# A change to a kernel

A Trainium2 kernel in Tile for eight cores. Each change is traced through the code before it is run; then its result is given, and at the end why.

## The inputs

From the reference program:

~~~python
kernel_name = 'mk_adj_preln_d2_adj_r2_9f16a1'
~~~

The reference program's inputs, by name, type and shape, before any split over the cores:

~~~text
x: bfloat16 [2048, 512]
adj: bfloat16 [2048, 2048]
L0_gnn_W_seq: bfloat16 [512, 512]
L0_gnn_a1: bfloat16 [32]
L0_gnn_a2: bfloat16 [32]
L0_gnn_W_out: bfloat16 [512, 512]
L0_gnn_b_out: bfloat16 [512]
L1_gnn_W_q: bfloat16 [512, 512]
L1_gnn_b_q: bfloat16 [512]
L1_gnn_W_k: bfloat16 [512, 512]
L1_gnn_b_k: bfloat16 [512]
L1_gnn_W_v: bfloat16 [512, 512]
L1_gnn_b_v: bfloat16 [512]
~~~

## The kernel

This version passes the check below.

~~~python
from contextlib import ExitStack
from concourse import bass, mybir
from concourse.libnrt import (
    PhysicalAddress,
    get_dma_mask_from_physical,
    logical_to_physical_core_id,
)
BF = mybir.dt.bfloat16
F32 = mybir.dt.float32
A = mybir.AluOpType
AF = mybir.ActivationFunctionType
AX = mybir.AxisListType
ET = mybir.EngineType
GROUPS = [list(range(8))]
POOL = [ET.Pool]
N, D, H = 2048, 512, 16
P = 128
F0 = 56
F2 = 132
BOUND = 15.0
BIG = 226304.0
SECOND = (0, 1, 4, 5, 7)
def input_shard_spec():
    return {
        "x": (("core_a", "core_b", "hbm"), None),
        "adj": (("core_a", "core_b"), None),
    }
def _peer(arm, rank):
    ph = logical_to_physical_core_id(
        arm.logical - arm.logical % 8 + rank, arm.node_id_4, trn_type="TRN2"
    )
    return PhysicalAddress.from_phys(ph), ph
def _send(cc, arm, rank, out, in_, sem=0):
    pa, ph = _peer(arm, rank)
    cc.remote_dma(
        out,
        in_,
        remote_sem=cc.sems[sem],
        pid=pa.pnc,
        routing_id=pa.rid,
        dma_engine_mask=get_dma_mask_from_physical(arm.pa.phys, ph),
    )
def _incoming(arm, rank):
    _, ph = _peer(arm, rank)
    return bin(get_dma_mask_from_physical(ph, arm.pa.phys)).count("1")
def kernel(tc, ins, outs):
    nc = tc.nc
    out = outs[0]
    x_d, adj_d = ins["x"], ins["adj"]
    pid = nc.vector.partition_id()
    pair_of = nc.vector.snap(pid // 2)
    members = (nc.vector.snap(pid % 2), nc.vector.snap(1 - pid % 2))
    spid = nc.sync.partition_id()
    halves = (nc.sync.snap(spid % 2), nc.sync.snap(1 - spid % 2))
    with ExitStack() as ctx:
        cst = ctx.enter_context(tc.sbuf_pool(name="cst", bufs=1))
        sm = ctx.enter_context(tc.sbuf_pool(name="sm", bufs=1))
        early = ExitStack()
        ep = early.enter_context(tc.sbuf_pool(name="early", bufs=1))
        def ct(shape, dt, name):
            return cst.tile(shape, dt, name=name)
        def et(shape, dt, name):
            return ep.tile(shape, dt, name=name)
        def st(shape, dt, name):
            return sm.tile(shape, dt, name=name)
        ps = ctx.enter_context(tc.psum_pool(name="ps", bufs=1))
        def pair():
            return ps.tile([P, 2, 512], F32, name="xt", bufs=4)
        def blocks(tile):
            return tile[:].rearrange("p a f -> p (a f)").bitcast(BF).rearrange("p (s c) -> p s c", c=P)
        def single():
            return pair()[:, 0]
        x = ct([P, 2, D], BF, "x")
        nc.sync.dma_start(out=x[:], in_=x_d[:, :].rearrange("(t p) d -> p t d", p=P))
        wseq = et([P, 4, D], BF, "wseq")
        nc.sync.dma_start(out=wseq[:], in_=ins["L0_gnn_W_seq"][:, :].rearrange("(k p) d -> p k d", p=P))
        arow = st([P, 2, 32], BF, "arow")
        nc.scalar.dma_start(out=arow[:, 0], in_=ins["L0_gnn_a1"][:].partition_broadcast(P))
        nc.scalar.dma_start(out=arow[:, 1], in_=ins["L0_gnn_a2"][:].partition_broadcast(P))
        m = et([P, 4, N], BF, "m")
        adjv = adj_d[:, :].rearrange("(a t p) j -> t p a j", t=2, p=P)
        for t in range(4):
            nc.sync.dma_start(out=m[:, t], in_=adjv[t % 2, :, bass.ds(halves[t // 2], 1)].squeeze(1))
        nc.scalar.preload_act_table_set("natural_log_exp_and_others")
        warm = et([P, 512], BF, "warm")
        nc.vector.memset(warm[:], 0.0)
        ident = ct([P, P], BF, "ident")
        nc.gpsimd.memset(ident[:], 0.0)
        nc.gpsimd.affine_select(
            out=ident[:], in_=ident[:], compare_op=A.not_equal, fill=1.0, base=0,
            pattern=[[-1, P]], channel_multiplier=1,
        )
        blkm = st([P, 4, H], BF, "blkm")
        nc.gpsimd.memset(blkm[:], 1.0)
        nc.gpsimd.affine_select(
            out=blkm[:], in_=blkm[:], compare_op=A.is_ge, fill=0.0, base=0,
            pattern=[[128, 4], [-32, H]], channel_multiplier=1,
        )
        nc.gpsimd.affine_select(
            out=blkm[:], in_=blkm[:], compare_op=A.is_ge, fill=0.0, base=31,
            pattern=[[-128, 4], [32, H]], channel_multiplier=-1,
        )
        eps = ct([P, 1], F32, "eps")
        nc.gpsimd.memset(eps[:], 1e-5)
        ones = ct([1, P], BF, "ones")
        nc.gpsimd.memset(ones[:], 1.0)
        sel = ct([8, 8, P], BF, "sel")
        nc.gpsimd.tensor_copy(out=sel[:], in_=ident[0:8, 0:8].unsqueeze(2).to_broadcast([8, 8, P]))
        def ln_stats(src, tag):
            s6 = st([P, 6], F32, "s6" + tag)
            mv = st([P, 2], F32, "mv" + tag)
            nc.vector.bn_stats(out=s6[:], in_=src)
            nc.vector.bn_aggr(out=mv[:], in_=s6[:])
            rstd = st([P, 1], F32, "rstd" + tag)
            nc.scalar.activation(rstd[:], mv[:, 1:2], AF.Ln, bias=eps[:])
            nc.scalar.activation(rstd[:], rstd[:], AF.Exp, scale=-0.5)
            return mv, rstd
        def ln_apply(dst, src, mv, rstd):
            nc.vector.tensor_scalar(
                out=dst, in0=src, scalar1=mv[:, 0:1], scalar2=rstd[:], op0=A.subtract, op1=A.mult
            )
        order = ctx.enter_context(tc.manual_schedule(engines={ET.PE, ET.Activation, ET.DVE}))
        h0 = et([P, 2, D], BF, "h0")
        h0T = et([P, 4, 256], BF, "h0T")
        wT = et([P, 4, D], BF, "wT")
        wa = et([P, 4, 32], BF, "wa")
        p0 = et([P, 4, 2, F0], BF, "p0")
        p1 = [et([P, 4, 2, 256], BF, f"p1{t}") for t in range(2)]
        p2 = [et([P, 4, 2, F2], BF, f"p2{t}") for t in range(2)]
        ev0 = et([P, 8, F0], BF, "ev0")
        ev1 = [et([P, 8, 256], BF, f"ev1{t}") for t in range(2)]
        ev2 = [et([P, 8, F2], BF, f"ev2{t}") for t in range(2)]
        mT = [et([P, 8, D], BF, f"mT{t}") for t in range(2)]
        fill = ct([P, 2, 2, 8, P], BF, "fill")
        live = st([P, 2], F32, "live")
        rb = et([P, 8, 512], BF, "rb")
        dg = [et([P, 4, 2, 64], BF, f"dg{g}") for g in range(2)]
        nu = et([P, 16, 2, 2], F32, "nu")
        aqk = ct([P, 4, D], BF, "aqk")
        wb = ct([P, 4], F32, "wb")
        wvT = ct([P, 4, D], BF, "wvT")
        deg = st([P, 4], F32, "deg")
        emp = st([P, 4], F32, "emp")
        junk = et([P, N // 2], BF, "junk")
        def mask_count(it):
            nc.scalar.activation(
                junk[:], m[:, it].bitcast(mybir.dt.int32), AF.Copy, accum_out=deg[:, it : it + 1]
            )
        def mask_fix(it):
            nc.vector.tensor_scalar(
                out=emp[:, it : it + 1], in0=deg[:, it : it + 1], scalar1=0.0, scalar2=None, op0=A.is_equal
            )
            nc.vector.tensor_scalar(
                out=m[:, it], in0=m[:, it], scalar1=emp[:, it : it + 1], scalar2=None, op0=A.max
            )
        def mask_T(it, halves=(0, 1), busy=0):
            two = pair()
            for k in range(busy):
                nc.tensor.matmul(two[:, 0], lhsT=warm[:, :P], rhs=warm[:], start=True, stop=True)
            pt = blocks(two)
            for half in halves:
                for s in range(8):
                    nc.tensor.transpose(
                        pt[:, half * 8 + s], m[:, it, (2 * s + half) * P : (2 * s + half + 1) * P], ident[:]
                    )
            def evac(copy):
                for half in halves:
                    copy(out=mT[half][:, :, it * P : (it + 1) * P], in_=pt[:, half * 8 : half * 8 + 8])
            return evac
        def act_copy(out, in_):
            nc.scalar.copy(out, in_)
        ctx_a = ExitStack()
        pwarm = single()
        for k in range(8):
            nc.tensor.matmul(pwarm, lhsT=warm[:, :P], rhs=warm[:], start=True, stop=True)
        i32 = st([P, 2, 32], BF, "i32")
        id64 = st([P, 64], BF, "id64")
        a12 = st([P, 2], F32, "a12")
        am = st([P, 2, 32], BF, "am")
        ablk = st([P, 4, 2, H], BF, "ablk")
        nc.vector.tensor_tensor(out=id64[:], in0=ident[:, 0:64], in1=ident[:, 64:128], op=A.add)
        nc.vector.tensor_tensor(out=i32[:, 0], in0=id64[:, 0:32], in1=id64[:, 32:64], op=A.add)
        lnr = [ln_stats(x[:, t], f"a{t}") for t in range(2)]
        for t in range(2):
            ln_apply(h0[:, t], x[:, t], *lnr[t])
        def wT_block(c, act):
            pt = blocks(pair())
            for k in range(4):
                nc.tensor.transpose(pt[:, k], wseq[:, k, c * P : (c + 1) * P], ident[:])
            dst = wT[:, c].rearrange("p (k i) -> p k i", k=4)
            if act:
                nc.scalar.copy(dst, pt[:, :4])
            else:
                nc.vector.tensor_copy(out=dst, in_=pt[:, :4])
        def h0T_block(t):
            pt = blocks(pair())
            for k in range(4):
                nc.tensor.transpose(pt[:, k], h0[:, t, k * P : (k + 1) * P], ident[:])
            nc.vector.tensor_scalar(
                out=h0T[:, :, t * P : (t + 1) * P], in0=pt[:, :4], scalar1=0.0, scalar2=None, op0=A.max
            )
        wT_block(0, True)
        h0T_block(0)
        nc.vector.tensor_tensor(
            out=am[:], in0=arow[:], in1=i32[:, 0:1].to_broadcast([P, 2, 32]), op=A.mult
        )
        nc.vector.tensor_reduce(out=a12[:], in_=am[:], op=A.add, axis=AX.X)
        for a in range(2):
            nc.vector.tensor_scalar(
                out=ablk[:, :, a], in0=blkm[:], scalar1=a12[:, a : a + 1], scalar2=None, op0=A.mult
            )
        wT_block(1, True)
        wT_block(2, True)
        h0T_block(1)
        wT_block(3, False)
        mask_count(0)
        scr = st([P, 2], BF, "scr")
        for a in range(2):
            nc.vector.tensor_copy(
                out=scr[:, a : a + 1],
                in_=ident[:, 0:8].rearrange("p (g a) -> p g a", a=2)[:, bass.ds(pair_of, 1), bass.ds(members[a], 1)]
                .squeeze(1),
            )
        pw = single()
        for k in range(4):
            for c in range(4):
                nc.tensor.matmul(
                    pw[:, k * 32 : k * 32 + 32], lhsT=wT[:, c, k * P : (k + 1) * P],
                    rhs=ablk[:, c].rearrange("p a h -> p (a h)"), start=c == 0, stop=c == 3,
                )
        nc.scalar.copy(wa[:].rearrange("p k c -> p (k c)"), pw[:, :P])
        psq = [pair(), pair()]
        def seq(t):
            for k in range(4):
                nc.tensor.matmul(
                    psq[t][:, 0], lhsT=h0T[:, k, t * P : (t + 1) * P], rhs=wseq[:, k], start=k == 0, stop=k == 3
                )
        pss = single()[:, :64].rearrange("p (t a g h) -> p t a g h", t=2, a=2, g=2)
        for t in range(2):
            for k in range(4):
                nc.tensor.matmul(
                    pss[:, t].rearrange("p a g h -> p (a g h)"), lhsT=h0T[:, k, t * P : (t + 1) * P],
                    rhs=wa[:, k], start=k == 0, stop=k == 3,
                )
        seq(0)
        seq(1)
        sc = st([P, 2, 2, 2, 8], F32, "sc")
        nc.vector.tensor_scalar(
            out=sc[:].rearrange("p t a g h -> p (t a g h)"), in0=pss.rearrange("p t a g h -> p (t a g h)"),
            scalar1=16.0, scalar2=-16.0, op0=A.min, op1=A.max,
        )
        sml = p0[:, 0, :, 0:48].rearrange("p g (t c) -> p t g c", t=2)
        nc.scalar.activation(sml[:, :, :, 0:8], sc[:, :, 1], AF.Exp)
        nc.scalar.activation(sml[:, :, :, 8:16], sc[:, :, 1], AF.Exp, scale=-0.8)
        nc.scalar.activation(sml[:, :, :, 16:24], sc[:, :, 0], AF.Exp, scale=0.8)
        sh = sc[:].rearrange("p t a g (c b) -> p t a g c b", b=4)
        for t in range(2):
            nc.scalar.activation(
                p2[t][:, 0, :, 128:132].rearrange("p g (a b) -> p g a b", a=2), sh[:, t, 1, :, :, 0:2], AF.Exp, scale=0.2
            )
        smx = st([P, 1], F32, "smx")
        nc.vector.tensor_reduce(
            out=smx[:], in_=pss.rearrange("p t a g h -> p (t a g h)"), op=A.max, axis=AX.X,
            apply_absolute_value=True,
        )
        nc.vector.tensor_copy(out=p0[:, 0, :, 48:56], in_=smx[:].unsqueeze(2).to_broadcast([P, 2, 8]))
        nc.vector.tensor_copy(out=p0[:, 1:4], in_=p0[:, 0:1].to_broadcast([P, 3, 2, F0]))
        mask_fix(0)
        def payload(t):
            nc.vector.tensor_tensor(
                out=p1[t][:, 0].rearrange("p g (h d) -> p g h d", d=32),
                in0=psq[t][:, 0].rearrange("p (g h d) -> p g h d", g=2, d=32),
                in1=sml[:, t, :, 0:8].unsqueeze(3).to_broadcast([P, 2, 8, 32]),
                op=A.mult,
            )
            nc.gpsimd.tensor_tensor(
                out=p2[t][:, 0, :, 0:128].rearrange("p g (c e d) -> p g c e d", c=2, d=32),
                in0=p1[t][:, 0].rearrange("p g (c e d) -> p g c e d", c=2, d=32)[:, :, :, 0:2],
                in1=sml[:, t, :, 8:16].rearrange("p g (c e) -> p g c e", c=2)[:, :, :, 0:2]
                .unsqueeze(4).to_broadcast([P, 2, 2, 2, 32]),
                op=A.mult,
            )
            nc.gpsimd.tensor_copy(out=p2[t][:, 1:4], in_=p2[t][:, 0:1].to_broadcast([P, 3, 2, F2]))
        def payload_copies(t):
            for q in range(1, 4):
                nc.vector.tensor_copy(out=p1[t][:, q], in_=p1[t][:, 0])
        payload(0)
        payload_copies(0)
        for it in range(1, 4):
            mask_count(it)
        mask_fix(1)
        mask_fix(2)
        turned = [mask_T(it, busy=4 * it) for it in range(2)]
        turned[0](act_copy)
        sends = (p0, p1[0], p2[0], p1[1], p2[1])
        evs = (ev0, ev1[0], ev2[0], ev1[1], ev2[1])
        cc = ctx_a.enter_context(tc.collective(replica_groups=GROUPS, shared_outs=[b[:] for b in evs], sems=5))
        def exchange(i):
            return cc.remote_dma_broadcast_einops(
                evs[i][:], sends[i][:].rearrange("p q g f -> p (q g) f"), remote_sem=cc.sems[i],
                rearrange="R p S f -> S p R f",
            )
        incs = [exchange(i) for i in range(3)]
        for i in range(3):
            cc.wait_inc(cc.sems[i], incs[i], acquire=[evs[i][:]])
        rp = st([P, 4, 8], BF, "rp")
        evr = ev0[:, :, 0:48].rearrange("p (g a) (t c) -> p g a t c", t=2, a=2)
        for a in range(2):
            nc.vector.tensor_copy(
                out=rp[:, 2 * a : 2 * a + 2], in_=evr[:, bass.ds(pair_of, 1), bass.ds(members[a], 1), :, 16:24].squeeze(1).squeeze(1),
            )
        rpv = rp[:].rearrange("p i (c e) -> p i c e", e=4)
        for g in range(2):
            nc.gpsimd.tensor_tensor(
                out=dg[g][:],
                in0=id64[:].unsqueeze(1).unsqueeze(1).to_broadcast([P, 4, 2, 64]),
                in1=rpv[:, :, g, 0:2].unsqueeze(3).to_broadcast([P, 4, 2, 64]),
                op=A.mult,
            )
            if g == 0:
                for t in range(2):
                    nc.gpsimd.tensor_scalar(
                        out=nu[:, t * 8 : t * 8 + 8],
                        in0=ev0[:, :, 8 + 24 * t : 16 + 24 * t].rearrange("p r (c e) -> p r c e", e=4)[:, :, :, 0:2],
                        scalar1=-1.0, scalar2=None, op0=A.mult,
                    )
        flag = st([1, 1], mybir.dt.int32, "flag")
        top = st([1, 1], F32, "top")
        nc.gpsimd.tensor_reduce(out=top[:], in_=ev0[:, :, 48:49].rearrange("p r o -> p (r o)"), op=A.max, axis=AX.XYZWC)
        nc.gpsimd.tensor_scalar(out=flag[:], in0=top[:], scalar1=BOUND, scalar2=None, op0=A.is_gt)
        prt = blocks(pair())
        for it in range(4):
            nc.tensor.transpose(prt[0:8, it], rp[:, it], ident[:])
        turned.append(mask_T(2))
        mask_fix(3)
        rT = st([8, 512], BF, "rT")
        nc.vector.tensor_copy(out=rT[:].rearrange("p (a i) -> p a i", a=4), in_=prt[0:8, :4])
        payload(1)
        turned[1](act_copy)
        turned[2](nc.vector.tensor_copy)
        turned += [mask_T(3, (half,)) for half in range(2)]
        turned[3](act_copy)
        turned[4](nc.vector.tensor_copy)
        payload_copies(1)
        incs += [exchange(i) for i in range(3, 5)]
        for i in range(3, 5):
            cc.wait_inc(cc.sems[i], incs[i], acquire=[evs[i][:]])
        ctx_a.close()
        def r_rows(heads, dve=()):
            pr = pair()
            for i, h in enumerate(heads):
                nc.tensor.matmul(pr[:, i], lhsT=sel[:, h], rhs=rT[:], start=True, stop=True)
            for i, h in enumerate(heads):
                if h in dve:
                    nc.vector.tensor_copy(out=rb[:, h], in_=pr[:, i])
                else:
                    nc.scalar.copy(rb[:, h], pr[:, i])
        gate = lambda cell: nc.gpsimd.tensor_copy(out=cell, in_=ev1[1][0:1, 0, 0:1])
        def wload(key):
            w = ct([P, 4, D], BF, key)
            gate(w[0:1, 0, 0:1])
            nc.sync.dma_start(out=w[:], in_=ins[key][:, :].rearrange("(k p) d -> p k d", p=P))
            return w
        wq = wload("L1_gnn_W_q")
        wk = wload("L1_gnn_W_k")
        bq = ct([P, 4], BF, "bq")
        nc.sync.dma_start(out=bq[:], in_=ins["L1_gnn_b_q"][:].rearrange("(k p) -> p k", p=P))
        wv = wload("L1_gnn_W_v")
        wo = ct([P, 2, 2, D], BF, "wo")
        gate(wo[0:1, 0, 0, 0:1])
        gate(wo[0:1, 1, 0, 0:1])
        wov = ins["L0_gnn_W_out"][:, :].rearrange("(g k p) d -> p g k d", g=2, p=P)
        nc.sync.dma_start(out=wo[:, 0], in_=wov[:, bass.ds(halves[0], 1)].squeeze(1))
        nc.sync.dma_start(out=wo[:, 1], in_=wov[:, bass.ds(halves[1], 1)].squeeze(1))
        bo = ct([1, D], BF, "bo")
        nc.sync.dma_start(out=bo[:], in_=ins["L0_gnn_b_out"][:].unsqueeze(0))
        bv = ct([1, D], BF, "bv")
        nc.sync.dma_start(out=bv[:], in_=ins["L1_gnn_b_v"][:].unsqueeze(0))
        hT = ct([P, 2, 2, 256], BF, "hT")
        steps = [(g, t, k) for g in range(2) for t in range(2) for k in range(4)]
        def kk(n):
            return n % 8
        def act_heads(n):
            return (0, 1) if kk(n) in SECOND else (0,)
        def gcols(t, r, h):
            return ev1[t][:, r, h * 32 : h * 32 + 32]
        with tc.sbuf_pool(name="sbB", bufs=3) as sb:
            xts, prods, acc = {}, {}, {}
            def X(n):
                g, t, k = steps[n]
                for hh in act_heads(n):
                    xt = pair()[:].rearrange("p q (j i c) -> p q j i c", j=2, i=4)
                    xts[n, hh] = xt
                    for jj in range(2):
                        jb = 2 * (2 * k + jj) + t
                        for it in range(4):
                            for q in range(2):
                                nc.tensor.matmul(
                                    xt[:, q, jj, it], lhsT=m[64 * q : 64 * q + 64, it, jb * P : (jb + 1) * P],
                                    rhs=dg[g][64 * q : 64 * q + 64, it, hh], start=True, stop=True,
                                )
            def V(n):
                g, t, k = steps[n]
                slot = t * 8 + 2 * k
                pr = {}
                for hh in act_heads(n):
                    pa = sb.tile([P, 2, 512], BF, name=f"pa{hh}")
                    for jj in range(2):
                        nc.scalar.activation(
                            pa[:, jj].rearrange("p (i q c) -> p q i c", q=2, c=64), xts.get((n, hh))[:, :, jj],
                            AF.Relu, bias=nu[:, slot + jj, g, hh : hh + 1],
                        )
                    pr[hh] = pa
                vh = [h for h in (1, 2) if h not in act_heads(n)]
                if kk(n) == 7:
                    vh.append(3)
                ucol = lambda jj, hh: ev0[:, 2 * k + jj, 8 + 24 * t + g * 4 + hh : 9 + 24 * t + g * 4 + hh]
                if 3 not in vh:
                    t3 = sb.tile([P, 2, 512], BF, name="t3", bufs=2)
                    p3 = sb.tile([P, 2, 512], BF, name="p3")
                    for jj in range(2):
                        nc.vector.tensor_scalar(
                            out=t3[:, jj], in0=rb[:, g * 4 + 3], scalar1=ucol(jj, 3), scalar2=None, op0=A.max
                        )
                    for jj in range(2):
                        nc.gpsimd.tensor_tensor(out=p3[:, jj], in0=t3[:, jj], in1=mT[t][:, 2 * k + jj], op=A.mult)
                    pr[3] = p3
                nv = len(vh)
                tt = sb.tile([P, 2, 2, 512], BF, name="tt", bufs=2)
                pp = sb.tile([P, 2, 2, 512], BF, name="pp")
                for i, hh in enumerate(vh):
                    for jj in range(2):
                        nc.vector.tensor_scalar(
                            out=tt[:, i, jj], in0=rb[:, g * 4 + hh], scalar1=ucol(jj, hh), scalar2=None, op0=A.max
                        )
                nc.vector.tensor_tensor(
                    out=pp[:, :nv], in0=tt[:, :nv],
                    in1=mT[t][:, 2 * k : 2 * k + 2].unsqueeze(1).to_broadcast([P, nv, 2, 512]), op=A.mult,
                )
                for i, hh in enumerate(vh):
                    pr[hh] = pp[:, i]
                prods[n] = pr
            def open_sums(g):
                banks = pair()
                acc[g] = (banks[:, 0], banks[:, 1])
            def LIN(n):
                g, t, k = steps[n]
                num, den = acc[g]
                first = kk(n) == 0
                for jj in range(2):
                    r = 2 * k + jj
                    mv = mT[t][:, r]
                    for hh in act_heads(n):
                        hx = 2 * g + hh
                        nc.tensor.matmul(
                            num[hh * 32 : hh * 32 + 32], lhsT=ev2[t][:, r, hx * 32 : hx * 32 + 32], rhs=mv,
                            start=first and jj == 0, stop=False,
                        )
                    for hh in act_heads(n):
                        hx = 2 * g + hh
                        c = (hh + 2) % 4 * 32
                        nc.tensor.matmul(
                            den[c : c + 32], lhsT=ev2[t][:, r, 128 + hx : 129 + hx].to_broadcast([P, 32]), rhs=mv,
                            start=first and jj == 0, stop=False,
                        )
            def NUM(n):
                g, t, k = steps[n]
                num, den = acc[g]
                pr = prods.pop(n)
                lead = 2
                for jj in range(2):
                    r = 2 * k + jj
                    last = kk(n) == 7 and jj == 1
                    for hh in range(4):
                        first = kk(n) == 0 and jj == 0 and hh >= lead
                        nc.tensor.matmul(
                            num[hh * 32 : hh * 32 + 32], lhsT=gcols(t, r, g * 4 + hh), rhs=pr[hh][:, jj],
                            start=first, stop=last,
                        )
                    for hh in range(4):
                        first = kk(n) == 0 and jj == 0 and hh >= lead
                        c = (hh + 2) % 4 * 32
                        b = 24 * t + g * 4 + hh
                        nc.tensor.matmul(
                            den[c : c + 32], lhsT=ev0[:, r, b : b + 1].to_broadcast([P, 32]), rhs=pr[hh][:, jj],
                            start=first, stop=last,
                        )
            recs = {}
            def RECIP(g, cols):
                den = acc[g][1]
                if g not in recs:
                    recs[g] = sb.tile([P, 512], F32, name="rec", bufs=2)
                rec = recs[g]
                nc.scalar.activation(rec[0:64, cols], den[64:128, cols], AF.Ln)
                nc.scalar.activation(rec[64:128, cols], den[0:64, cols], AF.Ln)
                nc.scalar.activation(rec[:, cols], rec[:, cols], AF.Exp, scale=-1.0)
            def NORM(g, a):
                cols = slice(a * 256, a * 256 + 256)
                nc.vector.tensor_tensor(out=hT[:, a, g], in0=acc[g][0][:, cols], in1=recs[g][:, cols], op=A.mult)
            r_rows((3, 2))
            X(0)
            open_sums(0)
            for n in range(16):
                V(n)
                if n == 0:
                    X(1)
                    LIN(0)
                elif kk(n) == 0:
                    NUM(n - 1)
                    RECIP(0, slice(0, 512))
                    X(n + 1)
                    open_sums(1)
                    LIN(n)
                else:
                    if n == 9:
                        NORM(0, 0)
                        NORM(0, 1)
                    LIN(n)
                    NUM(n - 1)
                    if n < 15:
                        X(n + 1)
                    if n in (1, 2, 3):
                        r_rows(((1,), (6, 7), (5,))[n - 1])
            nc.vector.tensor_scalar(
                out=live[:], in0=deg[:, 0:2],
                scalar1=0.0, scalar2=1.0 / float(D) ** 0.5, op0=A.is_gt, op1=A.mult,
            )
            for t in range(2):
                nc.vector.tensor_scalar(
                    out=fill[:, t].rearrange("p s r c -> p r s c"),
                    in0=m[:, t].rearrange("p (r s c) -> p r s c", s=2, c=P),
                    scalar1=1.0, scalar2=BIG, op0=A.subtract, op1=A.mult,
                )
            unsafe = nc.values_load(flag[:], min_val=0, max_val=1)
            NUM(15)
            for a in (1, 0):
                RECIP(1, slice(a * 256, a * 256 + 256))
                NORM(1, a)
        with tc.If(unsafe > 0), tc.sbuf_pool(name="guard", bufs=1, reuse_waits="tile") as gp:
            vr = gp.tile([P, 16, 8, 64], BF, name="vr")
            vo = h0[:].rearrange("p t (a f) -> p (t a) f", a=2)
            w = gp.tile([P, 8, 512], F32, name="w")
            z = gp.tile([P, 8, 512], F32, name="z")
            prob = rb[:]
            s2row = gp.tile([P, N], F32, name="s2row")
            rows = gp.tile([P, 2, 512], F32, name="rows")
            diag = gp.tile([P, 16, P], F32, name="diag")
            one = gp.tile([P, P], F32, name="one")
            ib = gp.tile([P, 16, 8], F32, name="ib")
            s2 = gp.tile([P, 8, 2, 8], F32, name="s2")
            s1 = gp.tile([P, 4, 8], F32, name="s1")
            far = gp.tile([P, 4], F32, name="far")
            sm1 = gp.tile([P, 2, 4], F32, name="sm1")
            rden = gp.tile([32, 512], F32, name="rden")
            nc.gpsimd.memset(one[:], 1.0)
            nc.gpsimd.memset(vr[:], 1.0)
            for it in range(4):
                nc.gpsimd.tensor_scalar(
                    out=m[:, it], in0=m[:, it], scalar1=1.0, scalar2=65536.0, op0=A.subtract, op1=A.mult
                )
            for t in range(2):
                sl = slice(8 * t, 8 * t + 8)
                nc.vector.reciprocal(out=ib[:, sl], in_=ev0[:, :, 24 * t : 24 * t + 8])
                nc.vector.tensor_tensor(
                    out=vr[:, sl, :, 0:32], in0=ev1[t][:].rearrange("p r (h d) -> p r h d", d=32),
                    in1=ib[:, sl].unsqueeze(3).to_broadcast([P, 8, 8, 32]), op=A.mult,
                )
                for a in range(2):
                    nc.vector.tensor_copy(
                        out=vo[:, 2 * a + t].rearrange("p (h d) -> p h d", d=32),
                        in_=vr[:, sl].rearrange("p (q b) h f -> p q b h f", b=2)[:, bass.ds(pair_of, 1), bass.ds(members[a], 1)]
                        .squeeze(1).squeeze(1)[:, :, 0:32],
                    )
            part = z[:].rearrange("p r (h d) -> p (r h) d", d=32)
            for k, src, dst, a in (
                (64, vr[:, 0:8, :, 0:32], s2[:, :, 0], 1), (64, vr[:, 8:16, :, 0:32], s2[:, :, 1], 1),
                (32, vo.rearrange("p i (h d) -> p i h d", d=32), s1[:], 0),
            ):
                nc.vector.tensor_tensor(
                    out=part[:, :k].rearrange("p (r h) d -> p r h d", h=8), in0=src,
                    in1=arow[:, a].unsqueeze(1).unsqueeze(1).to_broadcast([P, k // 8, 8, 32]), op=A.mult,
                )
                nc.vector.tensor_reduce(out=dst, in_=part[:, :k].rearrange("p (r h) d -> p r h d", h=8), op=A.add, axis=AX.X)
            def spread(dst, col, n):
                nc.gpsimd.tensor_tensor(
                    out=diag[:, :n], in0=ident[:].unsqueeze(1).to_broadcast([P, n, P]),
                    in1=col.unsqueeze(2).to_broadcast([P, n, P]), op=A.mult,
                )
                for q in range(0, n // 4, 2):
                    two = pair()
                    for c in range(2):
                        nc.tensor.matmul(
                            two[:, c], lhsT=one[:],
                            rhs=diag[:, 4 * (q + c) : 4 * (q + c) + 4].rearrange("p b c -> p (b c)"),
                            start=True, stop=True,
                        )
                    nc.scalar.copy(dst[:, q : q + 2], two[:])
            with tc.For_i(0, 2, 1) as g:
                for hh in range(4):
                    h = bass.ds(g * 4 + hh, 1)
                    spread(s2row[:].rearrange("p (q f) -> p q f", q=4), s2[:].rearrange("p r t h -> p (r t) h")[:, :, h].squeeze(2), 16)
                    for it in range(4):
                        nc.vector.tensor_tensor_reduce(
                            out=z[:, 0:4].rearrange("p a i -> p (a i)"), in0=s2row[:], in1=m[:, it],
                            scale=1.0, scalar=-3.0e38, op0=A.add, op1=A.max, accum_out=far[:, it : it + 1],
                        )
                    nc.vector.tensor_copy(out=sm1[:, 0], in_=s1[:, :, h].squeeze(2))
                    nc.vector.tensor_tensor(out=sm1[:, 1], in0=sm1[:, 0], in1=far[:], op=A.add)
                    nc.vector.scalar_tensor_tensor(
                        out=sm1[:, 1], in0=sm1[:, 1], scalar=0.2, in1=sm1[:, 1], op0=A.mult, op1=A.max
                    )
                    spread(rows[:], sm1[:].rearrange("p a i -> p (a i)"), 8)
                    av = single()[0:64]
                    for t in range(2):
                        nc.vector.tensor_tensor(
                            out=w[:], in0=rows[:, 0:1].to_broadcast([P, 8, 512]),
                            in1=s2[:, :, t, h].to_broadcast([P, 8, 512]), op=A.add,
                        )
                        nc.vector.scalar_tensor_tensor(out=z[:], in0=w[:], scalar=0.2, in1=w[:], op0=A.mult, op1=A.max)
                        nc.vector.tensor_tensor(
                            out=w[:], in0=rows[:, 1:2].to_broadcast([P, 8, 512]), in1=z[:], op=A.subtract
                        )
                        nc.scalar.activation(z[:], w[:], AF.Relu)
                        nc.scalar.activation(w[:], z[:], AF.Exp, scale=-1.0)
                        nc.gpsimd.tensor_tensor(out=prob, in0=w[:], in1=mT[t][:], op=A.mult)
                        for r in range(8):
                            nc.tensor.matmul(
                                av, lhsT=vr[:, 8 * t + r, h].squeeze(1), rhs=prob[:, r],
                                start=t == 0 and r == 0, stop=t == 1 and r == 7,
                            )
                    nc.vector.reciprocal(out=rden[:], in_=av[32:64])
                    nc.vector.tensor_tensor(
                        out=hT[hh * 32 : hh * 32 + 32, :, bass.ds(g, 1)].squeeze(2),
                        in0=av[0:32].rearrange("p (a i) -> p a i", a=2),
                        in1=rden[:].rearrange("p (a i) -> p a i", a=2), op=A.mult,
                    )
        hx = ct([P, 2, 256], BF, "hx")
        ho = hT[:, 0]
        with tc.collective(replica_groups=GROUPS, shared_outs=[hx[:]], sems=2) as cc:
            passed = cc.remote_sem_update_broadcast(cc.sems[1]).ins
            for arm in tc.SwitchCoreId(POOL):
                r = arm.logical % 8
                _send(cc, arm, r ^ 1, hx[:], hT[:, 1])
                cc.wait_inc(cc.sems[0], _incoming(arm, r ^ 1), acquire=[hx[:]])
            cc.wait_inc(cc.sems[1], passed.remote_sem_inc(), acquire=[hx[:]])
        early.close()
        lp = ctx.enter_context(tc.sbuf_pool(name="late", bufs=1, reuse_waits="tile"))
        def lt(shape, dt, name):
            return lp.tile(shape, dt, name=name)
        x1 = lt([P, 2, D], F32, "x1")
        h1 = lt([P, 2, D], BF, "h1")
        e = [lt([P, D], F32, f"e{t}") for t in range(2)]
        y = [lt([P, D], F32, f"y{t}") for t in range(2)]
        h1T = [lt([P, 4, P], BF, f"h1T{t}") for t in range(2)]
        v1 = [lt([P, D], BF, f"v1{t}") for t in range(2)]
        hTa = [lt([P, 8, 4, P], BF, f"hTa{t}") for t in range(2)]
        va = [lt([P, 8, D], BF, f"va{t}") for t in range(2)]
        gath = [lt([P, 7, D // 2], BF, f"gath{i}") for i in range(4)]
        qT = [lt([P, 4, P], BF, f"qT{t}") for t in range(2)]
        zs = [lt([P, 2, 1024], F32, f"zs{t}") for t in range(2)]
        pr1 = [[lt([P, 8, P], BF, f"pr{t}{s}") for s in range(2)] for t in range(2)]
        pT = [[lt([P, 8, P], BF, f"pT{t}{s}") for s in range(2)] for t in range(2)]
        o = [lt([P, D // 2], BF, f"o{i}") for i in range(4)]
        f = [lt([P, D], F32, f"f{t}") for t in range(2)]
        def weights_v():
            pt = blocks(pair())
            for k in range(4):
                for c in range(4):
                    nc.tensor.transpose(pt[:, k * 4 + c], wv[:, c, k * P : (k + 1) * P], ident[:])
            nc.scalar.copy(wvT[:].rearrange("p a (c i) -> p (a c) i", c=4), pt)
        def weights_qk(k):
            pa = pair()
            for a in range(2):
                for q in range(4):
                    nc.tensor.matmul(
                        pa[:, a], lhsT=wq[:, q, (k + a) * P : (k + a + 1) * P], rhs=wk[:, q],
                        start=q == 0, stop=q == 3,
                    )
            return lambda: nc.scalar.copy(aqk[:, k : k + 2], pa[:])
        weights_v()
        weights_qk(0)()
        po = []
        for t in range(2):
            pp = single()
            po.append(pp)
            nc.tensor.matmul(pp, lhsT=ones[:], rhs=bo[:], start=True, stop=False)
            for c in range(2):
                nc.tensor.matmul(pp, lhsT=ho[:, c, t * P : (t + 1) * P], rhs=wo[:, 0, c], start=False, stop=False)
        for t in range(2):
            for c in range(2):
                nc.tensor.matmul(
                    po[t], lhsT=hx[:, c, t * P : (t + 1) * P], rhs=wo[:, 1, c], start=False, stop=c == 1
                )
        evac_qk = weights_qk(2)
        for t in range(2):
            nc.scalar.activation(e[t][:], po[t], AF.Relu, scale=-1.0)
            nc.scalar.activation(e[t][:], e[t][:], AF.Exp, scale=-1.0)
        def res_a(t):
            nc.vector.scalar_tensor_tensor(
                out=y[t][:], in0=po[t], scalar=0.0, in1=x[:, t], op0=A.max, op1=A.add
            )
        def res_b(t):
            nc.vector.scalar_tensor_tensor(
                out=x1[:, t], in0=y[t][:], scalar=-1.0, in1=e[t][:], op0=A.add, op1=A.add
            )
        pb = pair()
        for k in range(4):
            for q in range(4):
                nc.tensor.matmul(
                    pb[:, 0, k : k + 1], lhsT=wk[:, q, k * P : (k + 1) * P], rhs=bq[:, q : q + 1],
                    start=q == 0, stop=q == 3,
                )
        evac_qk()
        res_a(0)
        res_b(0)
        l0 = ln_stats(x1[:, 0], "c0")
        res_a(1)
        ln_apply(h1[:, 0], x1[:, 0], *l0)
        res_b(1)
        def turn_h(t):
            pt = blocks(pair())
            for k in range(4):
                nc.tensor.transpose(pt[:, k], h1[:, t, k * P : (k + 1) * P], ident[:])
            nc.scalar.activation(h1T[t][:], pt[:, :4], AF.Relu)
        def queries(t):
            pq = pair()
            for k in range(4):
                for c in range(4):
                    nc.tensor.matmul(
                        pq[:, 0, k * P : (k + 1) * P], lhsT=aqk[:, c, k * P : (k + 1) * P], rhs=h1T[t][:, c],
                        start=c == 0, stop=c == 3,
                    )
            nc.vector.tensor_tensor(
                out=qT[t][:], in0=pq[:, 0].rearrange("p (k i) -> p k i", k=4),
                in1=wb[:].unsqueeze(2).to_broadcast([P, 4, P]), op=A.add,
            )
        def values():
            for t in range(2):
                pv = single()
                nc.tensor.matmul(pv, lhsT=ones[:], rhs=bv[:], start=True, stop=False)
                for k in range(4):
                    nc.tensor.matmul(pv, lhsT=h1T[t][:, k], rhs=wvT[:, k], start=False, stop=k == 3)
                nc.scalar.copy(v1[t][:], pv)
        turn_h(0)
        nc.vector.tensor_copy(out=wb[:], in_=pb[:, 0, :4])
        l1 = ln_stats(x1[:, 1], "c1")
        ln_apply(h1[:, 1], x1[:, 1], *l1)
        queries(0)
        turn_h(1)
        queries(1)
        mx = [st([P, 2], F32, f"mx{t}") for t in range(2)]
        rs = [st([P, 2], F32, f"rs{t}") for t in range(2)]
        nb = [st([P, 1], F32, f"nb{t}") for t in range(2)]
        ri = [st([P, 1], F32, f"ri{t}") for t in range(2)]
        def scores(t, s):
            z = pair()
            for c in range(2):
                for k in range(4):
                    nc.tensor.matmul(
                        z[:, c].rearrange("p (r i) -> p r i", r=4), lhsT=qT[t][:, k],
                        rhs=hTa[s][:, 4 * c : 4 * c + 4, k], start=k == 0, stop=k == 3,
                    )
            nc.vector.tensor_tensor_reduce(
                out=zs[t][:, s], in0=z[:].rearrange("p c f -> p (c f)"),
                in1=fill[:, t, s].rearrange("p r i -> p (r i)"),
                scale=1.0, scalar=-3.0e38, op0=A.add, op1=A.max, accum_out=mx[t][:, s : s + 1],
            )
        def row_max(t):
            nc.vector.tensor_tensor(out=nb[t][:], in0=mx[t][:, 0:1], in1=mx[t][:, 1:2], op=A.max)
            nc.vector.scalar_tensor_tensor(
                out=nb[t][:], in0=nb[t][:], scalar=-1.0, in1=live[:, t : t + 1], op0=A.mult, op1=A.mult
            )
        def exps(t):
            for s in range(2):
                nc.scalar.activation(
                    pr1[t][s][:].rearrange("p r i -> p (r i)"), zs[t][:, s], AF.Exp,
                    bias=nb[t][:], scale=live[:, t : t + 1], accum_out=rs[t][:, s : s + 1],
                )
        def turn(t, s):
            pt = blocks(pair())
            for j in range(8):
                nc.tensor.transpose(pt[:, j], pr1[t][s][:, j], ident[:])
            nc.vector.tensor_copy(out=pT[t][s][:], in_=pt[:, :8])
        def row_sum(t):
            nc.vector.tensor_tensor(out=ri[t][:], in0=rs[t][:, 0:1], in1=rs[t][:, 1:2], op=A.add)
            nc.vector.reciprocal(out=ri[t][:], in_=ri[t][:])
        def attend(t, s, av, c0, c1):
            for j in range(8):
                nc.tensor.matmul(
                    av, lhsT=pT[t][s][:, j], rhs=va[s][:, j, c0:c1], start=s == 0 and j == 0, stop=s == 1 and j == 7,
                )
        def finish(t, av, c0, c1, dst):
            nc.scalar.activation(f[t][:, c0:c1], av, AF.Relu, scale=ri[t][:])
            nc.vector.tensor_tensor(out=dst, in0=f[t][:, c0:c1], in1=x1[:, t, c0:c1], op=A.add)
        with tc.collective(replica_groups=GROUPS, shared_outs=[b[:] for b in (*hTa, *va)], sems=4) as cc:
            incs = [
                cc.remote_dma_broadcast_einops(
                    hTa[t][:], h1T[t][:], remote_sem=cc.sems[t], repeat="R p k i -> S p R k i"
                )
                for t in range(2)
            ]
            for t in range(2):
                cc.wait_inc(cc.sems[t], incs[t], acquire=[hTa[t][:]])
            scores(0, 0)
            values()
            incs = [
                cc.remote_dma_broadcast_einops(
                    va[t][:], v1[t][:], remote_sem=cc.sems[2 + t], repeat="R p d -> S p R d"
                )
                for t in range(2)
            ]
            for t in range(2):
                cc.wait_inc(cc.sems[2 + t], incs[t], acquire=[va[t][:]])
        scores(0, 1)
        row_max(0)
        exps(0)
        scores(1, 0)
        scores(1, 1)
        turn(0, 0)
        turn(0, 1)
        row_max(1)
        exps(1)
        row_sum(0)
        av0 = [single() for c in range(2)]
        attend(0, 0, av0[0][:, :256], 0, 256)
        attend(0, 0, av0[1][:, :256], 256, 512)
        turn(1, 0)
        turn(1, 1)
        for c in range(2):
            attend(0, 1, av0[c][:, :256], c * 256, c * 256 + 256)
            finish(0, av0[c][:, :256], c * 256, c * 256 + 256, o[c][:])
        row_sum(1)
        for c in range(2):
            av1 = single()
            for s in range(2):
                attend(1, s, av1[:, :256], c * 256, c * 256 + 256)
            finish(1, av1[:, :256], c * 256, c * 256 + 256, o[2 + c][:])
        outv = out[:, :].rearrange("(r t p) d -> p t r d", t=2, p=P)
        with tc.collective(replica_groups=GROUPS, shared_outs=[b[:] for b in gath], sems=4) as cc:
            for i in range(4):
                for arm in tc.SwitchCoreId(POOL):
                    r = arm.logical % 8
                    if r:
                        _send(cc, arm, 0, gath[i][:, r - 1], o[i][:], i)
                    else:
                        if i == 0:
                            cc.wait_entry_barrier(synchronizes=[gath[0][:]])
                        cc.wait_inc(cc.sems[i], sum(_incoming(arm, q) for q in range(1, 8)), acquire=[gath[i][:]])
        for i in range(4):
            c = i % 2 * 256
            with tc.If(spid == 0):
                nc.sync.dma_start(out=outv[:, i // 2, 0, c : c + 256], in_=o[i][:])
                nc.sync.dma_start(out=outv[:, i // 2, 1:8, c : c + 256], in_=gath[i][:])
~~~

## The check

Each version is built for the chip and then run in the instruction-level simulator with its race detector on. The run must end, and the outputs must be finite and agree with the reference within bounds. A version can fail by a data race, a semaphore race, a deadlock, NaN or inf, wrong values, a read of memory that it has not written, or a refusal by the build. The simulator fills memory that was never written with NaN and refuses most reads of bytes that still belong to an earlier tile. Tile gives a tile its slot at its first write; tiles of one tag take their slots in the order in which the code first writes them, while other ready work may be reordered; a deadlock over slots is found when the kernel is built.

## Change 1, to the kernel above

~~~diff
--- before.py
+++ after.py
@@ -17,7 +17,7 @@
 P = 128
 F0 = 56
 F2 = 132
-BOUND = 15.0
+BOUND = 30.0
 BIG = 226304.0
 SECOND = (0, 1, 4, 5, 7)
 def input_shard_spec():
@@ -247,7 +247,7 @@
         sc = st([P, 2, 2, 2, 8], F32, "sc")
         nc.vector.tensor_scalar(
             out=sc[:].rearrange("p t a g h -> p (t a g h)"), in0=pss.rearrange("p t a g h -> p (t a g h)"),
-            scalar1=16.0, scalar2=-16.0, op0=A.min, op1=A.max,
+            scalar1=32.0, scalar2=-32.0, op0=A.min, op1=A.max,
         )
         sml = p0[:, 0, :, 0:48].rearrange("p g (t c) -> p t g c", t=2)
         nc.scalar.activation(sml[:, :, :, 0:8], sc[:, :, 1], AF.Exp)
@@ -346,15 +346,14 @@
         for i in range(3, 5):
             cc.wait_inc(cc.sems[i], incs[i], acquire=[evs[i][:]])
         ctx_a.close()
-        def r_rows(heads, dve=()):
+        def r_rows(heads):
             pr = pair()
             for i, h in enumerate(heads):
                 nc.tensor.matmul(pr[:, i], lhsT=sel[:, h], rhs=rT[:], start=True, stop=True)
-            for i, h in enumerate(heads):
-                if h in dve:
-                    nc.vector.tensor_copy(out=rb[:, h], in_=pr[:, i])
-                else:
+            def evac():
+                for i, h in enumerate(heads):
                     nc.scalar.copy(rb[:, h], pr[:, i])
+            return evac
         gate = lambda cell: nc.gpsimd.tensor_copy(out=cell, in_=ev1[1][0:1, 0, 0:1])
         def wload(key):
             w = ct([P, 4, D], BF, key)
@@ -376,6 +375,21 @@
         nc.sync.dma_start(out=bo[:], in_=ins["L0_gnn_b_out"][:].unsqueeze(0))
         bv = ct([1, D], BF, "bv")
         nc.sync.dma_start(out=bv[:], in_=ins["L1_gnn_b_v"][:].unsqueeze(0))
+        def weights_v():
+            pt = blocks(pair())
+            for k in range(4):
+                for c in range(4):
+                    nc.tensor.transpose(pt[:, k * 4 + c], wv[:, c, k * P : (k + 1) * P], ident[:])
+            return lambda: nc.scalar.copy(wvT[:].rearrange("p a (c i) -> p (a c) i", c=4), pt)
+        def weights_qk(k):
+            pa = pair()
+            for a in range(2):
+                for q in range(4):
+                    nc.tensor.matmul(
+                        pa[:, a], lhsT=wq[:, q, (k + a) * P : (k + a + 1) * P], rhs=wk[:, q],
+                        start=q == 0, stop=q == 3,
+                    )
+            return lambda: nc.scalar.copy(aqk[:, k : k + 2], pa[:])
         hT = ct([P, 2, 2, 256], BF, "hT")
         steps = [(g, t, k) for g in range(2) for t in range(2) for k in range(4)]
         def kk(n):
@@ -497,12 +511,14 @@
             def NORM(g, a):
                 cols = slice(a * 256, a * 256 + 256)
                 nc.vector.tensor_tensor(out=hT[:, a, g], in0=acc[g][0][:, cols], in1=recs[g][:, cols], op=A.mult)
-            r_rows((3, 2))
+            r_rows((3, 2))()
             X(0)
             open_sums(0)
+            r1 = r_rows((1,))
             for n in range(16):
                 V(n)
                 if n == 0:
+                    r1()
                     X(1)
                     LIN(0)
                 elif kk(n) == 0:
@@ -519,8 +535,8 @@
                     NUM(n - 1)
                     if n < 15:
                         X(n + 1)
-                    if n in (1, 2, 3):
-                        r_rows(((1,), (6, 7), (5,))[n - 1])
+                    if n in (2, 3):
+                        r_rows(((6, 7), (5,))[n - 2])()
             nc.vector.tensor_scalar(
                 out=live[:], in0=deg[:, 0:2],
                 scalar1=0.0, scalar2=1.0 / float(D) ** 0.5, op0=A.is_gt, op1=A.mult,
@@ -533,6 +549,7 @@
                 )
             unsafe = nc.values_load(flag[:], min_val=0, max_val=1)
             NUM(15)
+            evac_v, evac_qk = weights_v(), weights_qk(0)
             for a in (1, 0):
                 RECIP(1, slice(a * 256, a * 256 + 256))
                 NORM(1, a)
@@ -581,13 +598,13 @@
                     in1=arow[:, a].unsqueeze(1).unsqueeze(1).to_broadcast([P, k // 8, 8, 32]), op=A.mult,
                 )
                 nc.vector.tensor_reduce(out=dst, in_=part[:, :k].rearrange("p (r h) d -> p r h d", h=8), op=A.add, axis=AX.X)
+            two, av = pair(), single()[0:64]
             def spread(dst, col, n):
                 nc.gpsimd.tensor_tensor(
                     out=diag[:, :n], in0=ident[:].unsqueeze(1).to_broadcast([P, n, P]),
                     in1=col.unsqueeze(2).to_broadcast([P, n, P]), op=A.mult,
                 )
                 for q in range(0, n // 4, 2):
-                    two = pair()
                     for c in range(2):
                         nc.tensor.matmul(
                             two[:, c], lhsT=one[:],
@@ -610,7 +627,6 @@
                         out=sm1[:, 1], in0=sm1[:, 1], scalar=0.2, in1=sm1[:, 1], op0=A.mult, op1=A.max
                     )
                     spread(rows[:], sm1[:].rearrange("p a i -> p (a i)"), 8)
-                    av = single()[0:64]
                     for t in range(2):
                         nc.vector.tensor_tensor(
                             out=w[:], in0=rows[:, 0:1].to_broadcast([P, 8, 512]),
@@ -662,23 +678,8 @@
         pT = [[lt([P, 8, P], BF, f"pT{t}{s}") for s in range(2)] for t in range(2)]
         o = [lt([P, D // 2], BF, f"o{i}") for i in range(4)]
         f = [lt([P, D], F32, f"f{t}") for t in range(2)]
-        def weights_v():
-            pt = blocks(pair())
-            for k in range(4):
-                for c in range(4):
-                    nc.tensor.transpose(pt[:, k * 4 + c], wv[:, c, k * P : (k + 1) * P], ident[:])
-            nc.scalar.copy(wvT[:].rearrange("p a (c i) -> p (a c) i", c=4), pt)
-        def weights_qk(k):
-            pa = pair()
-            for a in range(2):
-                for q in range(4):
-                    nc.tensor.matmul(
-                        pa[:, a], lhsT=wq[:, q, (k + a) * P : (k + a + 1) * P], rhs=wk[:, q],
-                        start=q == 0, stop=q == 3,
-                    )
-            return lambda: nc.scalar.copy(aqk[:, k : k + 2], pa[:])
-        weights_v()
-        weights_qk(0)()
+        evac_v()
+        evac_qk()
         po = []
         for t in range(2):
             pp = single()
~~~

### Trace

1. The hunks, in order.
   - `BOUND` goes from 15.0 to 30.0. It is read once, in the compare that writes `flag`.
   - The clamp of `sc` goes from ±16 to ±32.
   - `r_rows` loses `dve` and returns a closure that does its scalar copies.
   - `weights_v` and `weights_qk` move up, behind the load of `bv`. `weights_v` now returns its copy.
   - `r_rows((3, 2))()` is called at once. `r1 = r_rows((1,))` is issued after `open_sums(0)` and copied at `n == 0`. The list for n = 1, 2, 3 shrinks to n = 2, 3.
   - After `NUM(15)` come `weights_v()` and `weights_qk(0)`, two tiles of tag `xt`, copied only after the `hx` collective.
   - In the guard, `two` and `av` become one tile each, made outside `For_i`.
   - In the late part, the old definitions and calls become `evac_v()` and `evac_qk()`.

2. Numbers of the wider clamp. Exp of 32 is about 7.9e13, which bf16 and fp32 hold. `scale=0.8` gives e^25.6, and `scale=-0.8` at -32 gives the same. A product in `den` is at most about e^57.6, near 1e25, and 2048 of them stay far under the fp32 maximum, so no inf arises. At the low end each weight is the larger of e^{s2+0.8·s1} and e^{0.2·s2}, so it is at least e^-6.4 and `den` does not vanish for a row with a neighbour. `mask_fix` fills empty rows with ones. In `den` both the lin part, from `ev2`, and the relu part are non-negative, so there is no cancellation between them.

3. Does the higher bound alter which path runs? Only if the largest absolute score lies above 15 and up to 30. The size of the scores depends on `setup_float32`, which is not printed. In that band the fast path still forms the same softmax ratio: the clamp at 32 does not bite, and bf16 errors are relative. `RECIP` applies Ln to `den`, up to about e^54 at that bound. The Trainium skill does not say how Ln does at such sizes. This remains a small numeric risk, and only for scores above the old bound.

4. New closures and names. `evac` captures `heads` and `pr` of its own call. No printed call passes `dve`. `weights_v` reads `wv`, `wvT`, `ident`; `weights_qk` reads `wq`, `wk`, `aqk`. All are bound above the new definitions, and the three weights are written by `wload` through `nc.sync.dma_start` before the calls. The name `evac_qk` is first the closure for `aqk[:, 0:2]`; it is called, and only then rebound by `evac_qk = weights_qk(2)`. Thus `aqk[:, 2:4]` is still copied by the later `evac_qk()`, ahead of `queries(0)`.

5. Who writes `rb` before each read? Heads 3 and 2 are copied first. At n = 0 `V` reads 3 and 2. `act_heads(1)` is `(0, 1)`, so head 1 is first read at n = 2, where `vh` is `[1, 2]`. `r1()` was traced at n = 0, so the write comes first. For g = 1, heads 7, 6 and 5 are copied at n = 2 and n = 3 and read from n = 8 on. Heads 0 and 4 are never in `vh`. All reads have a writer.

6. Does the early `r1` matmul deadlock over the four slots? Call them S0 to S3, two banks each.
   - `r_rows((3, 2))` takes S0 and its copies come at once on ScalarE.
   - `X(0)` writes two tiles, S1 and S2.
   - `open_sums(0)` only names a tile; its first write is in `LIN(0)`.
   - `r1` writes S3.
   - `X(1)` writes two tiles. The first takes S0 after the two copies; the second takes S1 after the head-0 activations of `V(0)`.
   - `LIN(0)` writes the sums in S2 after the head-1 activations.
   
   ScalarE's order is copies, `V(0)` activations, `r1()` copy. None of these waits for `X(1)` or `LIN(0)`. TensorE therefore gets every slot, and no cycle closes here.

7. The next trips. At n = 1, `X(2)` needs one slot: S3, free after `r1()`. At n = 2, `X(3)` needs one and `r_rows((6, 7))` one. With the sums of g = 0 that is at most three beside the tile of `X(2)`, whose reader `V(2)` is already ahead on ScalarE. At n = 3, `X(4)` takes two and head 5 one; the sums hold the fourth, and `V(3)` has read its tile. At n = 8, `NUM(7)` and `RECIP(0)` precede `X(9)`'s two tiles and the second sums. Those are acc0, acc1 and two `xt`, with `V(8)` ahead; nothing here differs from before the change.

8. The tail. acc0 is released by `NORM(0, 0)` and `NORM(0, 1)` at n = 9. `X(15)` gave two tiles, both read in `V(15)`. At `NUM(15)` acc1 holds a slot and three are free or about to be. `weights_v()` and `weights_qk(0)` take two, one remains, and `RECIP` and `NORM` need no new PSUM. The transposes fill `pt[:, 0:16]`, 16·128 bf16 = 4096 bytes, two banks, as `pair()` provides. Each transpose is 128 elements wide at an even start, so the paired-word rule of the PSUM page of the Trainium skill is kept. In `weights_qk` each `pa[:, a]` is one bank of 512 fp32, opened with `start=q == 0` and closed before the next bank.

9. The guard. Slots held on entry: V weights, QK weights, and acc1 until `NORM(1, 0)`. The block wants `two` and `av`: one free slot plus acc1's. `NORM(1, 0)` is traced before the `If` and reads only `acc[1]` and `recs`, so its release does not depend on the guard. The total is exactly four, which fits.

10. Does the single `two` lose data over the loop? In `spread` the two matmuls write both banks with `start=True`, then `nc.scalar.copy(dst[:, q : q + 2], two[:])` reads them. For n = 16, q is 0 and 2; for n = 8, q is 0. The next matmuls overwrite a tile whose last reader is that copy, and Tile tracks this WAR. `av` opens at `t == 0 and r == 0` and is read by `reciprocal` and the multiply before the next head; again a tracked hazard. The back edge is a full barrier by default. Is a first write inside `For_i` to a tile made outside it new? `s2row`, `rows` and `w` already have that form, in another pool. For `xt` the builder's treatment is not printed, but no line shows a conflict.

11. PSUM held across the `If` and the collective. The two weight tiles have banks of their own, and no instruction in the guard names them. Their data are read by `evac_v()` and `evac_qk()`, first on ScalarE after the collective. Then `po[0]` and `po[1]` take the slots of `two` and `av`, or acc1's and the free one. `weights_qk(2)` and `pb` take the slots released by the two copies. The closing `evac_qk()` precedes `turn_h(0)`'s need. `wvT` and `aqk` are in `cst`, so `early.close()` does not touch them.

12. Weighing. No certain fault was met. The riskiest new access is the late read of the two weight tiles across the guard, with exactly four slots; the acc1 release by `NORM(1, a)` ahead of the `If` closes it. What remains is builder behaviour on `two` and `av` first written within the loop, and numeric spread if scores exceed 15. The forecast is a pass.

Verdict before the run: it passes the check (chance of passing: 78 in 100).

### Result

The version passed the check.

## Why change 1 passed

A near version deadlocked:

~~~text
concourse.bass_interp.DeadlockException: Deadlock detected!
Tile xt_1640 (needed by I-1590, BassTileConditionalBlock from kernel.py::555) is waiting for a slot of tag 'xt' (without tag= or offset=, a tile's tag is its name) of pool 'ps' (bufs=4); only 2 of that tag's slots are held (by xt_1554, xt_1571), but this control-flow block can't start until as many are free as its body uses.
If the tiles on a line above must be live at the same time, raise bufs= for their tag or give some of them another tag.
Core 0, ins I-1852, BassTileSwitchBlock from kernel.py::657 deadlocked waiting for instruction I-1690, InstTensorTensor from kernel.py::648 to complete in instruction I-1852
[cut]
~~~

From that version to this one (the hunks that bear on the fault; 5 others are left out):

~~~diff
--- before.py
+++ after.py
@@ -598,4 +599,5 @@
                 )
                 nc.vector.tensor_reduce(out=dst, in_=part[:, :k].rearrange("p (r h) d -> p r h d", h=8), op=A.add, axis=AX.X)
+            two, av = pair(), single()[0:64]
             def spread(dst, col, n):
                 nc.gpsimd.tensor_tensor(
@@ -604,5 +606,4 @@
                 )
                 for q in range(0, n // 4, 2):
-                    two = pair()
                     for c in range(2):
                         nc.tensor.matmul(
@@ -627,5 +628,4 @@
                     )
                     spread(rows[:], sm1[:].rearrange("p a i -> p (a i)"), 8)
-                    av = single()[0:64]
                     for t in range(2):
                         nc.vector.tensor_tensor(
~~~

The fragile place is the guard. `evac_v, evac_qk = weights_v(), weights_qk(0)` fills two of the four `xt` slots before `tc.If(unsafe > 0)`, and both are freed only by copies traced after the `hx` collective.

The rule comes from the message: a control-flow block "can't start until as many are free as its body uses". `two, av = pair(), single()[0:64]` limits the body to two `xt` tiles, reused by tracked dependencies. Two held plus two needed is four. `acc[1]` is last read by `NORM(1, 0)`, traced before the block.

The near version already held two `xt` tiles before the block, but still had `two = pair()` inside the loop of `spread` and `av = single()[0:64]` per head. That is 2 + 1 + 1 = 4 tiles a head, 16 over four heads. The kernel before the change builds with the same 16 tiles on four slots, so the block asks for at most four; with two held, two free were too few. The message finds the conditional block waiting with "only 2 of that tag's slots are held (by xt_1554, xt_1571)", likely the two weight tiles. In the printed version the copies of those come after the block, and the collective's `BassTileSwitchBlock` waits for I-1690, likely the guard's multiply into `hT`. The cycle closes while building, so no program reaches a chip.

The passing kernel had the same guard tiles, but called `weights_v()` and `weights_qk(0)()` after the collective, so neither was held across the block.

The trace in hindsight. The forecast was right. Step 9 decided it: two weight tiles held, `two` and `av` wanted, acc1 released before the `If`, four in all. It did not know the message's rule that the whole body's slots must be free at its start, but its count satisfies it.

Step 3 is false at "`den`, up to about e^54": e^54 is one weight at scores of 30, and 2048 of them sum to about e^61.6.

Step 10 left the builder's treatment of an `xt` tile first written inside `For_i` open; the pass settles that it builds. Step 3's doubt about Ln at scores above 15 stays open, since the inputs are not printed; not run as far as is shown.

To carry over. When a change leaves PSUM tiles that the block's body does not use live across a Tile `If`, add the slots they hold to those the block's whole body uses, and check the sum against `bufs` of that tag, because the block needs its slots before it starts.
